# A change to a kernel

A Trainium2 kernel in raw Bass. Each change is traced through the code before it is run; then its result is given, and at the end why.

## The inputs

The reference program's inputs, by name, type and shape:

~~~text
x: float32 [16, 128, 256]
ctx_2048: float32 [16, 128, 256]
mask_BxSxS2_ff0: float32 [16, 128, 128]
g_xattn: float32 [4]
g_ffn: float32 [4]
L0_xattn_Wq: float32 [512, 256]
L0_xattn_Wk: float32 [256, 64]
L0_xattn_Wv: float32 [256, 64]
L0_xattn_Wsk: float32 [256, 64]
L0_xattn_Wsv: float32 [256, 64]
L0_xattn_Wo: float32 [256, 256]
L0_ffn_router_w: float32 [8, 256]
L0_ffn_w1: float32 [8, 256, 128]
L0_ffn_w2: float32 [8, 256, 128]
L0_ffn_w3: float32 [8, 128, 256]
L1_xattn_gamma: float32 []
L1_ffn_gate_w: float32 [8, 256]
L1_ffn_expert_w: float32 [8, 256, 256]
L1_ffn_expert_b: float32 [8, 256]
L2_xattn_wq: float32 [256, 256]
L2_xattn_bq: float32 [256]
L2_xattn_wk: float32 [256, 256]
L2_xattn_bk: float32 [256]
L2_xattn_wv: float32 [256, 256]
L2_xattn_bv: float32 [256]
L2_xattn_wo: float32 [256, 256]
L2_xattn_bo: float32 [256]
L2_ffn_factors: float32 [8, 256, 256]
L2_ffn_bias: float32 [256]
L3_ffn_w12: float32 [8, 256, 256]
L3_ffn_w3: float32 [8, 256, 128]
L3_ffn_router_w: float32 [8, 256]
L3_ffn_expert_bias: float32 [8]
L3_ffn_sw1: float32 [1024, 256]
L3_ffn_sw2: float32 [1024, 256]
L3_ffn_sw3: float32 [256, 1024]
~~~

## The kernel

This version passes the check below. Parts that the changes do not touch are left out, as marked.

~~~python
import numpy as np
from contextlib import ExitStack
import concourse.bass as bass
from concourse import mybir
F32 = mybir.dt.float32
BF16 = mybir.dt.bfloat16
F32R = mybir.dt.float32r
U32 = mybir.dt.uint32
I32 = mybir.dt.int32
ALU = mybir.AluOpType
ACT = mybir.ActivationFunctionType
AX = mybir.AxisListType
NB = 16
T = 128
C = 256
NC = C // 128
# ... lines 17 to 34 left out
TOP_E = 8
# ... lines 36 to 40 left out
    def __init__(self, sem, per, credit=0, base=0):
        self.sem, self.per, self.credit = sem, per, base + credit
        self.given = credit
    def at(self, item, k):
        return item * self.per + (k + self.credit)
def bass_program(nc, a, out, n_stages=8):
    ctx = ExitStack()
    with ctx:
# ... lines 49 to 55 left out
        def bank(n, k=1):
            return psum[:, 512 * n:512 * (n + k)]
        x = sb("x", [128, NB, C])
        ident = sb("ident", [128, 128])
# ... lines 60 to 66 left out
        x_done = Flag(sem("x_done"), 1)
# ... lines 68 to 72 left out
        xn = sb("xn", [128, 2, 2, C])
# ... lines 74 to 127 left out
        lg = sb("lg", [128, 2, TOP_E])
# ... lines 129 to 190 left out
        def over(at, name, shape, dt=F32):
# ... lines 192 to 301 left out
        LN = [("stats", 1, 0), ("mv", 1, 0), ("veps", 1, 0), ("rstd", 1, 0), ("xn", 1, 0)]
        stage_flags(0, [
            ("ctx_loaded0", 16, 0), ("ctx_loaded1", 16, 0),
            ("stats", 1, 0), ("mv", 1, 0), ("veps", 1, 0), ("rstd", 1, 0), ("xn", 1, 0), ("xnT_psum", 1, 0), ("xnT", 1, 0),
# ... lines 306 to 310 left out
        def ff_flags(s):
            names = LN + [("xnT_psum", 1, 0), ("xnT", 1, 0), ("y", {3: 4, 5: 1, 7: 8}[s], 4 if s == 7 else 0),
# ... lines 313 to 315 left out
            else:
                names += [("lg_psum", 1, 0), ("lg", 1, 1), ("xnTh", 1, 0), ("xnTl", 1, 0)]
# ... lines 318 to 322 left out
        STEPS_R = 13
# ... lines 324 to 335 left out
        R7 = Flag(route.sem, 18, 0, STEPS_R * (NB // 2))
# ... lines 337 to 370 left out
        ends[0] = (x_done.sem, NB)
# ... lines 372 to 375 left out
        for n, s in enumerate((2, 4, 6)):
            ends[s] = (x_done.sem, NB * (n + 2))
# ... lines 378 to 409 left out
        def front_stats(dve, t):
            sl = 2 + t % 2
            dve.wait_ge(x_done.sem, t + 1)
# ... lines 413 to 432 left out
        def front_transpose(pe, t):
# ... lines 434 to 438 left out
            for c in range(NC):
                o = nc.tensor.transpose(bank(0)[:, 256 + 128 * c:256 + 128 * (c + 1)], xn1[:, t % 4, 128 * c:128 * (c + 1)], ident[:])
# ... lines 441 to 622 left out
        def ln_apply(s, dve, b, i4, out_):
            F = lambda n: f[s, n]
            dve.wait_ge(F("rstd").sem, F("rstd").at(b, 1))
            nc.vector.tensor_scalar(out_, x[:, b], mv[:, i4, 0:1], rstd[:, i4], ALU.subtract, ALU.mult).then_inc(F("xn").sem, 1)
        def rstd_step(st, pool):
            F = lambda n: f[st, n]
            def rs(b, s):
                pool.wait_ge(F("mv").sem, F("mv").at(b, 1))
                plain(pool)
                nc.gpsimd.tensor_scalar(veps[:, s], mv[:, s, 1:2], EPS_LN, None, ALU.add).then_inc(F("veps").sem, 1)
                pool.wait_ge(F("veps").sem, F("veps").at(b, 1))
                nc.gpsimd.tensor_tensor(rstd[:, s], veps[:, s], minus_half[:], ALU.pow).then_inc(F("rstd").sem, 1)
            return rs
        def pool_stage(st, pool):
            rs = rstd_step(st, pool)
            step = 4 if st % 2 else 2
            with pool.Fori(0, NB // step) as i:
                for u in range(step):
                    rs(i * step + u, u)
# ... lines 642 to 653 left out
        def pipeline(eng, first, body, last, ahead=1, n_items=NB):
            first()
            body(None, 0, ahead, 0, ahead // 2, 0)
            loops = (n_items - 1 - ahead) // 2
            with eng.Fori(0, loops) as i:
                for u in range(2):
                    body(i * 2 + u, i * 2 + (u + 1), i * 2 + (u + 1 + ahead), (u + 1) % 2, i + (1 + u + ahead) // 2, i + (1 + u) // 2)
            for b in range(2 * loops + 1, n_items):
                n = b + ahead if b + ahead < n_items else None
                body(b - 1, b, n, b % 2, n and n // 2, b // 2)
            last(n_items - 1, (n_items - 1) % 2)
# ... lines 665 to 667 left out
        def among(b):
            return not isinstance(b, int) or 0 <= b < NB
        def s0_dve(dve):
# ... lines 671 to 698 left out
            def update(p):
                wait("y", p, 1)
                V.scalar_tensor_tensor(x[:, p], bank(2)[:, 0:C], gates[:, 0:1], x[:, p], ALU.mult, ALU.add).then_inc(x_done.sem, 1)
# ... lines 702 to 711 left out
            def body(i, s, half_i):
# ... lines 713 to 727 left out
                if among(m):
                    if isinstance(i, int) and i == 0:
# ... lines 730 to 742 left out
                if among(m):
                    ln_apply(0, dve, m, s, xn[:, s, 0])
# ... lines 745 to 779 left out
        def s0_act(act):
# ... lines 781 to 790 left out
            def body(i, s, half_i):
# ... lines 792 to 795 left out
                if i == NB + 2:
                    act.wait_ge(x_done.sem, NB)
# ... lines 798 to 816 left out
                if among(m):
                    wait("xnT_psum", m, 1)
# ... lines 819 to 835 left out
        def s0_pe(pe):
# ... lines 837 to 840 left out
            def known(b, k=0):
                return not isinstance(b, int) or b > 0 or k > 0
            def transpose_xn(m, s):
                wait("xn", m, 1)
                if known(m):
                    wait("qkv", m - 1, 2)
                for c in range(NC):
                    t = nc.tensor.transpose(bank(0)[:, 128 * c:128 * (c + 1)], xn[:, s, 0, 128 * c:128 * (c + 1)], ident[:])
                t.then_inc(F("xnT_psum").sem, 1)
# ... lines 850 to 871 left out
            def scores(b, s, k):
                if known(b, k):
                    wait("mx", b, k)
                plain(pe)
                fill = SCORE_FILLS[k]
                w, m = QUERY_WINDOWS[fill[0][0]][1], len(fill)
                mk = MASK_AT[fill[0][0]]
                for e in range(2):
                    h = slice(64 * e, 64 * e + 64)
                    MM(bank(4 + e)[:, 0:m * w].rearrange("p (u w) -> p u w", w=w), ohq0[h], mskq[h, mk:mk + w].unsqueeze(1).to_broadcast([64, m, w]), start=True, stop=False, skip_group_check=True)
                for u, (qb, j) in enumerate(fill):
                    k0 = QUERY_WINDOWS[qb][0]
                    for e in range(2):
                        h = slice(64 * e, 64 * e + 64)
                        t = MM(bank(4 + e)[:, u * w:(u + 1) * w], qTs[s][h, j, qb].rearrange("p g q -> p (g q)"), kTs[s][h, j, k0:k0 + w], start=False, stop=True, skip_group_check=True)
                t.then_inc(F("sq").sem, 1)
# ... lines 888 to 916 left out
            def body(i, s, half_i):
# ... lines 918 to 921 left out
                if among(b):
                    if isinstance(i, int) and i == 0:
# ... lines 924 to 926 left out
                    scores(b, s, 0)
# ... lines 928 to 932 left out
                if among(pp):
                    wait("pvc", pp, 1)
                    if known(pp):
                        pe.wait_ge(x_done.sem, pp)
                    for g in range(G0):
                        t = nc.tensor.transpose(bank(2)[:, 128 * g:128 * (g + 1)], bc_sb[:, 128 * g:128 * (g + 1)], ident[:])
                    t.then_inc(F("pvT").sem, 1)
                if among(b):
                    scores(b, s, 1)
# ... lines 942 to 945 left out
                if among(pp):
                    wait("on", pp, 1)
                    for c in range(NC):
                        t = nc.tensor.transpose(bank(2)[:, C + 128 * c:C + 128 * (c + 1)], o_n[:].rearrange("p q h -> p (q h)")[:, 128 * c:128 * (c + 1)], ident[:])
                    t.then_inc(F("oT_psum").sem, 1)
                if among(b):
                    scores(b, s, 2)
# ... lines 953 to 960 left out
                if among(b):
                    scores(b, s, 3)
# ... lines 963 to 973 left out
                if among(b):
                    scores(b, s, 4)
                if among(n):
                    if isinstance(i, int) and i == -1:
# ... lines 978 to 980 left out
                    if among(pp):
                        pe.wait_ge(x_done.sem, pp + 1)
# ... lines 983 to 996 left out
        def s0_pool(pool):
            F = lambda n: f[0, n]
            P = nc.gpsimd
            rs = rstd_step(0, pool)
# ... lines 1001 to 1019 left out
            def place_values(b, s):
                if not isinstance(b, int) or b >= 2:
# ... lines 1022 to 1033 left out
            def body(i, s, half_i):
# ... lines 1035 to 1037 left out
                if among(m):
                    rs(m, s)
# ... lines 1040 to 1073 left out
        def s4_weight_quant(dve, i):
# ... lines 1075 to 1095 left out
            else:
                t = V.tensor_scalar(diag[:, n], ident[:], sc[:, 1:2], None, ALU.mult)
# ... lines 1098 to 1121 left out
        def ff_front_dve(st, dve, p, s):
            ff_stats(st, dve, p, s)
            ff_apply(st, dve, p, s)
        def ff_stats(st, dve, p, s):
            F = lambda n: f[st, n]
            for u in range(2):
                nc.vector.bn_stats(stats[:, 2 * s + u], x[:, 2 * p + u]).then_inc(F("stats").sem, 1)
            for u in range(2):
                dve.wait_ge(F("stats").sem, F("stats").at(2 * p + u, 1))
                plain(dve)
                nc.vector.bn_aggr(mv[:, 2 * s + u], stats[:, 2 * s + u]).then_inc(F("mv").sem, 1)
        def ff_apply(st, dve, p, s):
            for u in range(2):
                ln_apply(st, dve, 2 * p + u, 2 * s + u, xn[:, s, u])
        def ff_front_pe(st, pe, p, s):
            F = lambda n: f[st, n]
            pe.wait_ge(F("xn").sem, F("xn").at(2 * p + 1, 1))
            for c in range(NC):
                for u in range(2):
                    t = nc.tensor.transpose(bank(0)[:, 256 * c + 128 * u:256 * c + 128 * (u + 1)], xn[:, s, u, 128 * c:128 * (c + 1)], ident[:])
            t.then_inc(F("xnT_psum").sem, 1)
        def ff_front_act(st, act, p, s):
            F = lambda n: f[st, n]
            act.wait_ge(F("xnT_psum").sem, F("xnT_psum").at(p, 1))
            nc.scalar.copy(xnT[:, s], bank(0).rearrange("p (c t) -> p c t", c=NC)).then_inc(F("xnT").sem, 1)
            if st != 5:
                nc.scalar.copy(xnTh[:, s], bank(0).rearrange("p (c t) -> p c t", c=NC)).then_inc(F("xnTh").sem, 1)
        def router_pe(st, pe, p, s):
            F = lambda n: f[st, n]
            pe.wait_ge(F("xnT").sem, F("xnT").at(p, 1))
            pe.wait_ge(F("lg").sem, F("lg").at(p, 0))
# ... lines 1153 to 1160 left out
        def router_step(st, dve, p, s, k):
# ... lines 1162 to 1165 left out
            src = sel8 if st == 7 else lg
            if k == 0:
                dve.wait_ge(F("lg_psum").sem, F("lg_psum").at(p, 1))
                V.tensor_copy(lg[:], bank(1)[:, 0:16].rearrange("p (u e) -> p u e", u=2)).then_inc(F("lg").sem, 1)
                return
            if k == 1:
                dve.wait_ge(F("lg").sem, F("lg").at(p, 1))
# ... lines 1173 to 1222 left out
        def router_act(st, act, p):
            F = lambda n: f[st, n]
            if st == 7:
                act.wait_ge(F("lg").sem, F("lg").at(p, 1))
                nc.scalar.activation(th[:], lg[:], ACT.Tanh, scale=0.5).then_inc(F("tanh").sem, 1)
            else:
                act.wait_ge(F("route").sem, F("route").at(p, 2))
                nc.scalar.activation(th[:, :, 0:1], dl[:], ACT.Tanh, scale=0.5).then_inc(F("tanh").sem, 1)
        GROUP_TILES = (0, 8, 12, 4)
        WAY_PAIRS = (4, 5, 6, 7)
        HALF = 4
        R_STEPS = {"first": range(0, 4), "hot": range(4, 8), "weights": range(8, 14), "rows": range(14, 18)}
        WAY_STATS = {(0, 2): 4, (0, 5): 5, (1, 3): 6, (1, 6): 7}
        WAY_APPLY = {(0, 4): 4, (0, 7): 5, (1, 5): 6, (1, 7): 7}
        WAY_TRANSPOSE = {(0, 5): 4, (1, 0): 5, (1, 6): 6, (2, 0): 7}
        WAY_LOGITS = {(0, 6): 4, (1, 1): 5, (1, 7): 6, (2, 1): 7}
        WAY_LOGITS_COPY = {(0, 7): 4, (1, 2): 5, (1, 7): 6, (2, 2): 7}
        PAIR_STATS = {(0, 0): 1, (1, 0): 2, (1, 7): 3, (3, 0): 4, (4, 0): 5, (5, 0): 6, (6, 0): 7}
        TANH = {(0, 4): 0, (1, 2): 1, (2, 2): 2, (2, 4): 3}
        ROUTE = {(0, 5): (0, "first"), (0, 6): (0, "hot"), (0, 7): (0, "weights"), (1, 0): (0, "rows"),
                 (1, 3): (1, "first"), (1, 4): (1, "hot"), (1, 5): (1, "weights"), (1, 6): (1, "rows"),
                 (2, 3): (2, "first"), (2, 4): (2, "hot"), (2, 5): (2, "weights"), (2, 6): (2, "rows"),
                 (2, 7): (3, "first"), (3, 0): (3, "hot"), (3, 1): (3, "weights"), (3, 2): (3, "rows")}
        PLACES = {(0, 7): 0, (1, 5): 1, (2, 5): 2, (3, 1): 3}
        SCATTER_AT = ((8, 10, 12, 13), (16, 17, 19, 21), (22, 23, 24, 25))
# ... lines 1248 to 1253 stand in the diff
            r = way_pos(n)
            for u in range(2):
                nc.vector.bn_stats(statsR[:, r, u], x[:, 2 * n + u]).then_inc(r7_stats.sem, 1)
            for u in range(2):
                dve.wait_ge(r7_stats.sem, r7_stats.at(r, u + 1))
                nc.vector.bn_aggr(mvR[:, r, u], statsR[:, r, u]).then_inc(r7_mv.sem, 1)
        def way_rstd(pool, n):
            r = way_pos(n)
            P = nc.gpsimd
            pool.wait_ge(r7_mv.sem, r7_mv.at(r, 2))
            P.tensor_scalar(vepsR[:], mvR[:, r, :, 1:2], EPS_LN, None, ALU.add).then_inc(r7_rstd.sem, 1)
            pool.wait_ge(r7_rstd.sem, r7_rstd.at(r, 1))
            P.tensor_tensor(rstdR[:, r], vepsR[:], minus_half[:].unsqueeze(1).to_broadcast([128, 2, 1]), ALU.pow).then_inc(r7_rstd.sem, 1)
            pool.wait_ge(r7_rstd.sem, r7_rstd.at(r, 2))
            for u in range(2):
                P.tensor_scalar(nmrR[:, r, u], mvR[:, r, u, 0:1], rstdR[:, r, u], -1.0, ALU.mult, ALU.mult).then_inc(r7_rstd.sem, 1)
        def way_apply(act, n):
            r = way_pos(n)
            act.wait_ge(r7_rstd.sem, r7_rstd.at(r, 4))
            for u in range(2):
                nc.scalar.activation(xnR[:, r, u], x[:, 2 * n + u], ACT.Identity, scale=rstdR[:, r, u], bias=nmrR[:, r, u]).then_inc(r7_xn.sem, 1)
        def way_transpose(pe, n):
# ... lines 1276 to 1279 left out
            for c in range(NC):
                for u in range(2):
                    o = nc.tensor.transpose(bank(1)[:, 256 * c + 128 * u:256 * c + 128 * (u + 1)], xnR[:, r, u, 128 * c:128 * (c + 1)], ident[:])
# ... lines 1283 to 1304 left out
        def pair_logits(pe, n):
            F = lambda k: f[7, k]
            pe.wait_ge(F("xnTh").sem, F("xnTh").at(n, 1))
            for u in range(2):
                for c in range(NC):
                    o = nc.tensor.matmul(bank(0)[:, 8 * u:8 * u + 8], xnT[:, n % 2, c, T * u:T * (u + 1)], wr[:, 2, c], start=(c == 0), stop=(c == NC - 1))
            o.then_inc(F("lg_psum").sem, 1)
        def pair_logits_copy(dve, n):
# ... lines 1313 to 1317 left out
            nc.vector.tensor_copy(lgq[:, gi % 2, u:u + 2], bank(0)[:, 0:16].rearrange("p (u e) -> p u e", u=2)).then_inc(F("lg").sem, 1)
        def group_tanh(act, gi):
            T0 = GROUP_TILES[gi]
            for n in (T0 // 2, T0 // 2 + 1):
                fl, k = (f[7, "lg"], n) if n < HALF else (r7_lg, way_pos(n))
                act.wait_ge(fl.sem, fl.at(k, 1))
            if gi:
                act.wait_ge(R7.sem, R7.at(gi - 1, 1))
            nc.scalar.activation(thq[:], lgq[:, gi % 2], ACT.Tanh, scale=0.5).then_inc(th7.sem, 1)
        def group_places(pe, gi):
            last = (1, 2, 3, 3)[gi]
            pe.wait_ge(f[7, "lg"].sem, f[7, "lg"].at(last, 1))
            pe.wait_ge(R7.sem, R7.at(gi, 8))
# ... lines 1331 to 1336 left out
        def group_step(dve, gi, k):
# ... lines 1338 to 1341 left out
            if gi or k:
                dve.wait_ge(R7.sem, R7.at(gi, k))
# ... lines 1344 to 1390 left out
            o.then_inc(R7.sem, 1)
        def group_scatter(pool, gi, tiles=range(4), slots=()):
            T0 = GROUP_TILES[gi]
            pool.wait_ge(R7.sem, R7.at(gi, 18))
            plain(pool)
            for u in tiles:
                if u < len(slots):
                    pool.wait_ge(f[7, "h"].sem, f[7, "h"].at(0, slots[u]))
                    plain(pool)
                n = (T0 + u) // 2
                src = xnD[:, n, u % 2] if n < HALF else xnR[:, way_pos(n), u % 2]
                for k in range(2):
                    pool.indirect_dma_start(out=xs[:], out_offset=bass.IndirectOffsetOnAxis(ap=rows_u[:, T0 + u, k:k + 1], axis=0),
                                            in_=src, in_offset=None).then_inc(scattered[u], 16)
        def group_count(dve):
            dve.wait_ge(place7.sem, place7.at(3, 1))
            with nc.allow_low_precision(reason="counts of at most 16"):
                nc.vector.tensor_reduce(earlier[:], hot2[:].rearrange("p t e -> p e t"), axis=AX.X, op=ALU.add).then_inc(count_psum, 1)
        def group_count_pe(pe):
            pe.wait_ge(count_psum, 3)
            pe.wait_ge(r7_lg.sem, r7_lg.at(3, 1))
            nc.tensor.matmul(bank(1)[:, 0:8], onesb[:], earlier[:], start=True, stop=True, skip_group_check=True).then_inc(count_psum, 1)
        def s7_pe(pe):
# ... lines 1414 to 1429 stand in the diff
                    o = bank(2 + j % UP_RING)[:, 256 * v:256 * (v + 1)]
                    for c in range(NC):
                        k = UP + 512 * j + 256 * c + 128 * v
                        wh, wl = w7h[:, k:k + 128], w7l[:, k:k + 128]
                        MM(o, wh, xnTh[:, b % 2, c], start=(c == 0), stop=False)
                        MM(o, wh, xnTl[:, b % 2, c], start=False, stop=False)
                        t = MM(o, wl, xnTh[:, b % 2, c], start=False, stop=(c == NC - 1))
                t.then_inc(F("up").sem, 1)
            def down(b, i):
                pe.wait_ge(F("hl").sem, F("hl").at(b, i + 1))
                if i == 0:
                    pe.wait_ge(F("acc").sem, F("acc").at(b, -1))
                k = DOWN + C * i
                wh, wl = w7h[:, k:k + C], w7l[:, k:k + C]
                for u in range(2):
                    o = bank(6 + b % 2)[:, C * u:C * (u + 1)]
                    hh, hl = (h[:, i % 4, T * u:T * (u + 1)] for h in (hTh, hTl))
                    MM(o, hh, wh, start=(i == 0 and u == 0), stop=False, skip_group_check=True)
                    MM(o, hh, wl, start=False, stop=False, skip_group_check=True)
                    t = MM(o, hl, wh, start=False, stop=(i == 7), skip_group_check=True)
                t.then_inc(F("y").sem, 1)
# ... lines 1451 to 1457 stand in the diff
                    way_transpose(pe, WAY_TRANSPOSE[b, j])
                if (b, j) in WAY_LOGITS:
                    way_logits(pe, WAY_LOGITS[b, j])
                if (b, j) in PLACES:
# ... lines 1462 to 1469 stand in the diff
                for j in range(8):
                    up(b, j)
                    if j >= DISTANCE:
                        down(b, j - DISTANCE)
                    elif b % HALF:
                        down(b - 1, 8 - DISTANCE + j)
                    fronts(b, j)
                if b % HALF == HALF - 1:
                    for i in range(8 - DISTANCE, 8):
                        down(b, i)
                if b == HALF - 1:
                    tiles_pe(pe, L7)
                    for fl in (L7.t_low, L7.u_h, L7.h_low, L7.d_out):
                        pe.wait_ge(fl.sem, fl.at(N_TILES, 0))
        def s7_act(act):
            F = lambda n: f[7, n]
            def high(b, i):
                act.wait_ge(F("h").sem, F("h").at(b, i + 1))
                nc.scalar.copy(hTh[:, i % 4], hTf[:, i % 4]).then_inc(F("hh").sem, 1)
            def fronts(b, j):
                n = b + 1
                if n < NB // 2 and j == (5 if n == HALF else 2):
                    ff_front_act(7, act, n, n % 2)
                if (b, j) in WAY_APPLY:
                    way_apply(act, WAY_APPLY[b, j])
                if (b, j) in WAY_TRANSPOSE:
# ... lines 1496 to 1502 stand in the diff
                    act.wait_ge(F("h").sem, F("h").at(b, j - 1))
                    nc.scalar.activation(sil[:, j % 2], bank(2 + j % UP_RING)[:, 0:256], ACT.Silu).then_inc(F("silu").sem, 1)
                    if j > 0:
                        high(b, j - 1)
                    elif b % HALF:
                        high(b - 1, 7)
                    fronts(b, j)
                if b % HALF == HALF - 1:
                    high(b, 7)
                if b == HALF - 1:
                    tiles_act(act, L7)
        def s7_dve(dve):
            F = lambda n: f[7, n]
            V = nc.vector
            def multiply(b, j):
                dve.wait_ge(F("silu").sem, F("silu").at(b, j + 1))
                dve.wait_ge(F("y").sem, F("y").at(b, j - 3))
                V.tensor_tensor(hTf[:, j % 4], sil[:, j % 2], bank(2 + j % UP_RING)[:, 256:512], ALU.mult).then_inc(F("h").sem, 1)
            def low(b, i):
                dve.wait_ge(F("hh").sem, F("hh").at(b, i + 1))
                V.tensor_tensor(hTl[:, i % 4], hTf[:, i % 4], hTh[:, i % 4].bitcast(F32), ALU.subtract).then_inc(F("hl").sem, 1)
            def add_shared(p):
                dve.wait_ge(F("y").sem, F("y").at(p, 8))
                if p >= 6:
# ... lines 1527 to 1537 stand in the diff
                COMBINE.setdefault((slot // 8, slot % 8), []).append(t)
# ... lines 1539 to 1547 stand in the diff
                    low_x(7, dve, n, n % 2)
                if n < HALF and j == 4:
                    pair_logits_copy(dve, n)
                if (b, j) in WAY_LOGITS_COPY:
                    way_logits_copy(dve, WAY_LOGITS_COPY[b, j])
                if (b, j) in ROUTE:
                    gi, part = ROUTE[b, j]
                    for k in R_STEPS[part]:
                        group_step(dve, gi, k)
                if (b, j) == (3, 3):
                    group_count(dve)
                for k in TABLE_AT.get((b, j), ()):
# ... lines 1560 to 1567 stand in the diff
                for j in range(8):
                    multiply(b, j)
                    if j > 0:
                        low(b, j - 1)
                    elif b % HALF:
                        low(b - 1, 7)
                    if b % HALF and j == DISTANCE:
                        add_shared(b - 1)
                    fronts(b, j)
                if b % HALF == HALF - 1:
                    low(b, 7)
                    add_shared(b)
# ... lines 1580 to 1609 stand in the diff
                if j < N_TILES:
                    sl = j % 8
                    if j >= 8:
                        sp.wait_ge(L.t_psum.sem, L.t_psum.at(j - 8, 1))
                    row = sp.value_load(table[0:1, 0, j:j + 1], min_val=0, max_val=TOP_E * REGION + (TOP_E - 1) * T)
                    sp.dma_start(L.xt[:, sl], xs[bass.ds(row, T)]).then_inc(xt_in[sl], 16)
            def store(j):
                sp.wait_ge(L.d_out.sem, L.d_out.at(j, 1))
                sp.dma_start(ys[T * j:T * (j + 1)], L.yt[:, j % 3]).then_inc(y_out[j % 3], 16)
            sp.wait_ge(table_ready, TABLE_STEPS + L.base * (TABLE_STEPS + RESULT_STEPS))
            for k in range(4):
                sp.wait_ge(scattered[k], 128 * (1 + L.base))
            for j in range(6):
                load(j)
            if L.st == 1:
                sp.dma_start(wq_n, a["w4n"].rearrange("p (w o c) -> p w o c", w=2, o=2)).then_inc(w_loaded[4], 16)
            for j in range(N_TILES):
                load(j + 6)
                store(j)
        def tiles_pe(pe, L):
            MM = nc.tensor.matmul
            def transposes(j):
# ... lines 1632 to 1637 left out
                for c in range(NC):
                    o = nc.tensor.transpose(bank(j % 2)[:, 128 * c:128 * (c + 1)], L.xt[:, sl, 128 * c:128 * (c + 1)], ident[:])
# ... lines 1640 to 1651 left out
            def transpose_h(j):
# ... lines 1653 to 1655 left out
                nc.tensor.transpose(bank(4 + j % 2)[:, 0:128], L.ht[:, j % 2], ident[:]).then_inc(L.h_psum.sem, 1)
# ... lines 1657 to 1720 left out
        def tiles_dve(dve, L):
# ... lines 1722 to 1734 left out
            for j in range(N_TILES + 1):
# ... lines 1736 to 1744 left out
                if L.st == 1 and n_stages > 4 and 10 <= j < 10 + 28:
# ... lines 1746 to 1763 left out
        def s3_pe(pe):
# ... lines 1765 to 1790 left out
            pipeline(pe, first, body, lambda p, s: None, n_items=NB // 2)
        def s3_act(act):
            def front(b, s):
                ff_front_act(3, act, b, s)
# ... lines 1795 to 1800 left out
            pipeline(act, first, lambda p, b, n, s, turn, turn_b: front(n, 1 - s) if n is not None else None, lambda p, s: None, n_items=NB // 2)
        def s3_dve(dve):
# ... lines 1803 to 1815 left out
            def body(p, b, n, s, turn, turn_b):
                acc = F("acc")
                router_done(3, dve, b)
                if n is not None:
                    ff_stats(3, dve, n, 1 - s)
# ... lines 1821 to 1837 left out
            pipeline(dve, first, body, lambda p, s: None, n_items=NB // 2)
        def s5_pe(pe):
# ... lines 1840 to 1849 left out
            pipeline(pe, lambda: ff_front_pe(5, pe, 0, 0), body, lambda p, s: None, n_items=NB // 2)
        def s5_act(act):
            with act.Fori(0, NB // 4) as i:
                for u in range(2):
                    ff_front_act(5, act, i * 2 + u, u)
        def s5_dve(dve):
# ... lines 1856 to 1860 left out
            def body(p, b, n, s, turn, turn_b):
                xs = x[:, bass.ds(2 * b, 2)]
                V.tensor_tensor(xs, xs, fb[:].unsqueeze(1).to_broadcast([128, 2, C]), ALU.add).then_inc(F("bias").sem, 1)
                if n is not None:
                    dve.wait_ge(F("xnT_psum").sem, F("xnT_psum").at(b, 1))
# ... lines 1866 to 1869 left out
            pipeline(dve, first, body, lambda p, s: None, ahead=2, n_items=NB // 2)
# ... lines 1871 to 1910 left out
        def normalise(V, eng, n, s):
# ... lines 1912 to 1915 left out
            V.tensor_scalar(xn[:, s, 0], x[:, n], mv[:, s, 0:1], rstd[:, s], ALU.subtract, ALU.mult).then_inc(f[2, "xn"].sem, 1)
        def operands(V, eng, n, s):
            fl, stored = f[2, "xn"], f[2, f"q_stored{s}"]
# ... lines 1919 to 1921 left out
            split3(V, eng, xn[:, s, 0], lambda r: xparts[:, s, r], xres[:], f[2, "parts"], n)
        def s2_pool(pool):
            F = lambda n: f[2, n]
            P = nc.gpsimd
            rs = rstd_step(2, pool)
# ... lines 1927 to 1929 left out
            def add(p):
                wait("on", p, 1)
                P.tensor_tensor(x[:, p], x[:, p], q_tmp[:], ALU.add).then_inc(x_done.sem, 1)
# ... lines 1933 to 1939 left out
            def body(i, s):
# ... lines 1941 to 1952 left out
                if inside(n):
                    rs(n, 1 - s)
# ... lines 1955 to 1963 left out
        def s2_dve(dve):
# ... lines 1965 to 1973 left out
            def scale(p, s):
                wait("rden", p, 1)
                if p > 0:
                    dve.wait_ge(x_done.sem, NB + p)
# ... lines 1978 to 1982 left out
            def body(i, s):
# ... lines 1984 to 1987 left out
                if inside(n):
                    if n >= 2:
                        wait("xn", n - 2, 1)
# ... lines 1991 to 2006 left out
            if n_stages > 4:
# ... lines 2008 to 2027 left out
        def s2_pe(pe):
# ... lines 2029 to 2032 left out
            def scores(b, k):
                if k < 2:
                    if b > 0:
                        wait("mx", b - 1, k + 3)
                else:
                    wait("mx", b, k - 1)
                if k == 0:
                    pe.wait_ge(q_in2[b % 3], b // 3 * 96 + 96)
                    pe.wait_ge(k_in2[b % 3], b // 3 * 96 + 96)
                qt, h0 = k // 2, 4 * (k % 2)
                for h in range(4):
                    t = MM(bank(4 - 4 * (k % 2), 2)[:, 256 * h:256 * (h + 1)], qop[0:96, b % 3, h0 + h, 128 * qt:128 * (qt + 1)], kop[b % 3][0:96, h0 + h], start=True, stop=True)
                t.then_inc(F("sq").sem, 1)
# ... lines 2046 to 2070 left out
            def body(i, s):
# ... lines 2072 to 2074 left out
                if inside(b):
                    scores(b, 2)
# ... lines 2077 to 2079 left out
                if inside(b):
                    scores(b, 3)
# ... lines 2082 to 2086 left out
                if inside(n):
                    scores(n, 0)
# ... lines 2089 to 2096 left out
                if inside(n):
                    scores(n, 1)
# ... lines 2099 to 2113 left out
        def s4_pool(pool):
            F = lambda n: f[4, n]
            P = nc.gpsimd
            rs = rstd_step(4, pool)
# ... lines 2118 to 2126 left out
            rs(0, 0)
            split(0, 0, 0, False)
            rs(1, 1)
            split(1, 1, 0, False)
            with pool.Fori(0, NB // 2 - 1) as i:
                for u in range(2):
                    rs(i * 2 + (u + 2), u)
                    split(i * 2 + (u + 2), u, i + 1)
        def s4_dve(dve):
# ... lines 2136 to 2139 left out
            def quantise(b, s):
                wait("xn", b, 1)
                quant(dve, xn[:, s, 0], qx[:], qsc[:, s], qt_f[:], F("quant"), b, 0)
# ... lines 2143 to 2163 left out
            def update(p, n):
# ... lines 2165 to 2172 left out
                V.tensor_tensor(x[:, p], x[:, p], q_tmp[:], ALU.add).then_inc(x_done.sem, 1)
            def first():
                ln_stats(4, dve, 0, None, 0)
                ln_apply(4, dve, 0, 0, xn[:, 0, 0])
                quantise(0, 0)
                scale(0, 0)
            def body(p, b, n, s, turn, turn_b):
# ... lines 2180 to 2186 left out
                if n is not None:
                    ln_apply(4, dve, n, 1 - s, xn[:, 1 - s, 0])
# ... lines 2189 to 2201 left out
            pipeline(dve, first, body, last)
        def s4_act(act):
# ... lines 2204 to 2241 left out
            pipeline(act, first, body, lambda p, s: (copy_values(p), copy_o(p)))
        def s4_pe(pe):
# ... lines 2244 to 2264 left out
            def transpose_q(b):
                wait("qdve", b, 3)
                qv = qpad[:].rearrange("p h d -> p (h d)")
                for g in range(4):
                    t = nc.tensor.transpose(bank(0)[:, 128 * g:128 * (g + 1)], qv[:, 128 * g:128 * (g + 1)], ident[:])
# ... lines 2270 to 2274 left out
            def values(p, s):
                ptv = PT[:, 0:2048].rearrange("p (r g q) -> p r g q", r=4, g=4)
                pe.wait_ge(x_done.sem, p + 2 * NB)
# ... lines 2278 to 2284 left out
            def transpose_values(p):
                wait("pvc", p, 1)
                plain(pe)
                for r in range(4):
                    t = nc.tensor.transpose(bank(3)[:, 128 * r:128 * (r + 1)], bc_sb[:, 128 * r:128 * (r + 1)], ident[:])
# ... lines 2290 to 2348 left out
            pipeline(pe, first, body, last)
# ... lines 2350 to 2362 left out
            with sp.Fori(0, NB // 2 - 1) as i:
                for u in range(2):
                    sp.wait_ge(F("s_psum").sem, F("s_psum").at(i * 2 + u, 1))
                    load_rows(i * 2 + (u + 2), u)
                    sp.wait_ge(F("w7_low").sem, F("w7_low").at(i * 2 + u, 1))
                    load_w(i * 2 + (u + 2), u)
                    sp.wait_ge(F("y").sem, F("y").at(i * 2 + u, 1))
                    load(i * 2 + (u + 2), u)
        sgm = PT[:, 5120:6144].rearrange("p (s n m) -> p s n m", s=2, n=2)
        def s6_dve(dve):
            F = lambda n: f[6, n]
            def norm(b, s):
                ln_stats(6, dve, b, None, s)
                ln_apply(6, dve, b, s, xn[:, s, 0])
            def first():
                norm(0, 0)
                norm(1, 1)
            def body(p, b, n, s, turn, turn_b):
# ... lines 2381 to 2390 stand in the diff
            with act.Fori(0, NB // 2) as i:
                for s in range(2):
                    b = i * 2 + s
                    act.wait_ge(F("s_psum").sem, F("s_psum").at(b, 1))
                    nc.scalar.activation(sgm[:, s], bank(2 + s).rearrange("p (n m) -> p n m", n=2), ACT.Sigmoid, scale=float(T) ** -0.5).then_inc(F("s").sem, 1)
                    act.wait_ge(F(f"w7_raw{s}").sem, F(f"w7_raw{s}").at(i, 16))
                    nc.scalar.copy(w7h[:, bass.ds(b * W7C, W7C)], w7_raw[:, s]).then_inc(F("w7_high").sem, 1)
        def s6_pe(pe):
            F = lambda n: f[6, n]
            MM = nc.tensor.matmul
            def scores(b, s, turn):
                pe.wait_ge(F("xn").sem, F("xn").at(b, 1))
                pe.wait_ge(F(f"rows_loaded{s}").sem, F(f"rows_loaded{s}").at(turn, 16))
                for n in range(2):
                    t = MM(bank(2 + s)[:, C * n:C * (n + 1)], xn[:, s, 0, 128 * n:128 * (n + 1)], cnat[:, s], start=True, stop=True)
                t.then_inc(F("s_psum").sem, 1)
# ... lines 2407 to 2419 stand in the diff
        def ctx_split(pool, fetch):
            def one(b, u, turn):
                first = isinstance(b, int) and b < 2
                last = isinstance(b, int) and b >= NB - 2
                pool.wait_ge(c_in[u], turn * 16 + 16)
                plain(pool)
                if not first:
                    pool.wait_ge(c_out[u], turn * 16)
                split3(nc.gpsimd, pool, cnat[:, u], lambda n: cparts[:, u, n], cres[:], c_parts, b)
                pool.wait_ge(c_parts.sem, c_parts.at(b, 4))
                pool.dma_start(kscr[b].rearrange("r p n -> p r n"), cparts[:, u]).then_inc(c_out[u], 16)
                if not last:
                    fetch(b + 2, u)
            return one
        @block.sync
        def _(sp):
            sp.dma_start(x[:, 0:2], a["x"][:, 0:2]).then_inc(loaded_x[0], 16)
            for t, name in ((w0x, "w0x"), (w0c, "w0c")):
# ... lines 2438 to 2451 left out
            if n_stages > 1:
                tiles_sp(sp, L1)
            if n_stages > 2:
# ... lines 2455 to 2458 left out
            if n_stages > 3:
                stage_over(sp, 3)
                sp.dma_start(factors, a["w5"]).then_inc(w_loaded[5], 16)
            if n_stages > 4:
# ... lines 2463 to 2465 left out
            if n_stages > 6:
                s6_sp(sp)
            if n_stages > 7:
                tiles_sp(sp, L7)
            done = sem("stored")
            for q in range(4):
                if n_stages == 8:
                    sp.wait_ge(f[7, "acc"].sem, f[7, "acc"].at(2 * q + 2, 0))
                    sp.wait_ge(combined7.sem, combined7.at(4 * q + 3, 1))
                else:
                    sp.wait_ge(*ends[n_stages - 1])
                sp.dma_start(out[:, 4 * q:4 * q + 4], x[:, 4 * q:4 * q + 4]).then_inc(done, 16)
            sp.wait_ge(done, 64)
        @block.scalar
        def _(act):
            for t, name in ((ident, "ident"), (gates, "gates")):
                act.dma_start(t[:], a[name]).then_inc(loaded_c, 16)
            for t, name in ((q_const, "q_const"), (k_const, "k_const"), (ohq0, "ohq0")):
                act.dma_start(t[:], a[name].bitcast(BF16)).then_inc(loaded_c, 16)
            act.dma_start(mxp0[:].rearrange("p q e r -> p (q e r)"), a["mxp0"].bitcast(BF16)).then_inc(loaded_c, 16)
            act.wait_ge(loaded_c, LOADS_0)
            A = nc.scalar
            A.activation(gates[:, 0:8], gates[:, 0:8], ACT.Tanh).then_inc(gates_ready, 1)
            for s in range(2):
                A.copy(q_parts[:, s, :, 48:64], q_const[:].rearrange("p (h r) -> p h r", h=H0))
                A.copy(k_parts[:, s, :, :, 48:64], k_const[:].rearrange("p (c h r) -> p c h r", c=2, h=HK0)).then_inc(gates_ready, 1)
            give(act, [(4, "p")])
            s0_act(act)
# ... lines 2494 to 2499 stand in the diff
                    prog()
        @block.vector
        def _(dve):
            V = nc.vector
            V.memset(minus_half[:], -0.5)
            V.memset(v0[:, 0], 0.0)
            V.memset(qpad[:], 0.0)
            V.memset(onesf[:], 1.0)
            V.memset(ones96[:], 1.0)
            V.memset(onesb[:], 1.0)
            V.memset(mxq4[:], 0.0)
            V.memset(dl[:], 0.0)
            V.memset(table[:], 0)
            V.memset(th[:], 0.0).then_inc(zero_ready, 1)
            dve.wait_ge(zero_ready, 2)
            for c, r0, m in ((0, 0, 128), (1, 0, 128), (2, 0, 128), (3, 0, 64), (4, 64, 32), (5, 96, 32)):
                for u in range(2):
                    V.memset(v0[r0:r0 + m, :, c].rearrange("p s (h w) -> p s h w", w=34)[:, :, 4 * u:4 * u + 4, 16 - 7 * u:17 - 7 * u], 1.0)
            give(dve, [(s, n) for s in (3, 5, 7) for n in ("h", "acc", "lg")])
# ... lines 2519 to 2521 left out
            V.tensor_copy(identb[:], ident[:])
# ... lines 2523 to 2529 left out
            if n_stages > 1:
# ... lines 2531 to 2533 left out
            if n_stages > 2:
                stage_over(dve, 2)
                s2_dve(dve)
            if n_stages > 3:
                stage_over(dve, 3)
                s3_dve(dve)
            if n_stages > 4:
                stage_over(dve, 4)
                V.tensor_copy(ident_r[:], ident[:]).then_inc(G.sem, 1)
# ... lines 2543 to 2545 left out
            if n_stages > 5:
# ... lines 2547 to 2550 left out
            if n_stages > 6:
                stage_over(dve, 6)
                s6_dve(dve)
            if n_stages > 7:
                stage_over(dve, 7)
                s7_dve(dve)
        @block.gpsimd
        def _(pool):
            P = nc.gpsimd
            P.memset(v0[:, 1], 0.0).then_inc(zero_ready, 1)
            pool.wait_ge(zero_ready, 2)
            P.memset(ebias[:].bitcast(F32), 0.0).then_inc(eb_split.sem, 1)
            def fetch(b, u):
                pool.dma_start(cnat[:, u], a["ctx"][:, b]).then_inc(c_in[u], 16)
            def bias_split():
                pool.wait_ge(eb_in, 16)
                split3(P, pool, eb_n[:], lambda r: eb_p[:, r], eb_r[:], eb_split, 0)
                pool.wait_ge(eb_split.sem, 5)
                pool.dma_start(escr.rearrange("r (p n) -> p r n", p=128), eb_p[:]).then_inc(eb_out, 16)
            def bias_rows():
                pool.wait_ge(eb_out, 16)
                for r in range(3):
                    pool.dma_start(ebias[32 * r:32 * r + 1], escr[r:r + 1]).then_inc(eb_loaded, 16)
            s0_pool(pool)
# ... lines 2575 to 2580 stand in the diff
                elif s == 2:
                    s2_pool(pool)
                elif s == 7:
                    s7_pool(pool)
                elif s == 4:
                    s4_pool(pool)
                    pool.wait_ge(w_loaded[5], 16)
                    fv = factors.rearrange("p (r c n) -> p r c n", r=8, c=NC)
                    P.tensor_copy(fsum, fv[:, 0]).then_inc(fsum_ready, 1)
                    for k in range(1, 8):
                        pool.wait_ge(fsum_ready, k)
                        P.tensor_tensor(fsum, fsum, fv[:, k], ALU.add).then_inc(fsum_ready, 1)
                else:
                    pool_stage(s, pool)
                if s == 3:
                    nc.gpsimd.memset(v4, 0.0).then_inc(v4_ready, 1)
                    pool.wait_ge(v4_ready, 1)
                    nc.gpsimd.memset(v4[:, :, :, 16:17], 1.0).then_inc(v4_ready, 1)
        @block.tensor
        def _(pe):
# ... lines 2601 to 2604 left out
            for s, prog in enumerate((None, lambda: tiles_pe(pe, L1), lambda: (s4_weights_pe(pe) if n_stages > 4 else None, s2_pe(pe)), lambda: s3_pe(pe), lambda: s4_pe(pe),
                                      lambda: s5_pe(pe), lambda: s6_pe(pe), lambda: s7_pe(pe))):
                if 0 < s < n_stages:
# ... lines 2608 to 2625 left out
def layouts(inp):
# ... lines 2627 to 2636 left out
    d["ident"] = np.eye(128, dtype=np.float32)
# ... lines 2638 to 2725 left out
~~~

## The check

Each version is built for the chip and then run in the instruction-level simulator with its race detector on. The run must end, and the outputs must be finite and agree with the reference within bounds. A version can fail by a data race, a semaphore race, a deadlock, NaN or inf, wrong values, a read of memory that it has not written, or a refusal by the build. The simulator fills memory that was never written with NaN and refuses most reads of bytes that still belong to an earlier tile. The race detector takes semaphore waits and drains, with what follows from them, as order. Queue order serves between TensorE's matmuls and transposes, except in the row-tile case below; on another engine it does not order a compute instruction's write after an earlier compute instruction's read, whatever the distance. It also counts as data races, when nothing orders them, two engines on one PSUM bank and 32-partition quadrant, reads included; two matmuls from different row tiles of one tiling mode into one bank and quadrant; and two Pool instructions in which different Q7 cores both read or both write the same 16 partitions, the cores being counted from each operand's start partition. A wait on an engine's compute instruction covers its earlier compute instructions. Most reads of SBUF or PSUM bytes last written under another tensor's name are refused, padding included.

## Change 1, to the kernel above

~~~diff
--- before.py
+++ after.py
@@ -1248,6 +1248,28 @@
         TABLE_AT = {(3, 5): range(0, 5), (3, 6): range(5, TABLE_STEPS)}
         def pair_xn(n):
             return xnD[:, n] if n < HALF else xn[:, n % 2]
+        def pair_slot(n):
+            return (n + 1) % 2
+        def pair_stats(dve, n):
+            ff_stats(7, dve, n, pair_slot(n))
+        def pair_apply(dve, n):
+            for u in range(2):
+                ln_apply(7, dve, 2 * n + u, 2 * pair_slot(n) + u, pair_xn(n)[:, u])
+        def pair_rstd(pool, n):
+            rs = rstd_step(7, pool)
+            for u in range(2):
+                rs(2 * n + u, 2 * pair_slot(n) + u)
+        def pair_transpose(pe, n):
+            F = lambda k: f[7, k]
+            pe.wait_ge(F("xn").sem, F("xn").at(2 * n + 1, 1))
+            if n == 1:
+                pe.wait_ge(F("lg").sem, F("lg").at(0, 1))
+            elif 2 <= n <= HALF:
+                pe.wait_ge(R7.sem, R7.at((0, 1, 3)[n - 2], 15))
+            for c in range(NC):
+                for u in range(2):
+                    o = nc.tensor.transpose(bank(0)[:, 256 * c + 128 * u:256 * c + 128 * (u + 1)], pair_xn(n)[:, u, 128 * c:128 * (c + 1)], ident[:])
+            o.then_inc(F("xnT_psum").sem, 1)
         def way_pos(n):
             return WAY_PAIRS.index(n)
         def way_stats(dve, n):
@@ -1414,16 +1436,6 @@
             F = lambda n: f[7, n]
             MM = nc.tensor.matmul
             UP, DOWN = TOP_E * UNIT, TOP_E * UNIT + 4096
-            def pair_transpose(n):
-                pe.wait_ge(F("xn").sem, F("xn").at(2 * n + 1, 1))
-                if n == 1:
-                    pe.wait_ge(F("lg").sem, F("lg").at(0, 1))
-                elif 2 <= n <= HALF:
-                    pe.wait_ge(R7.sem, R7.at((0, 1, 3)[n - 2], 15))
-                for c in range(NC):
-                    for u in range(2):
-                        o = nc.tensor.transpose(bank(0)[:, 256 * c + 128 * u:256 * c + 128 * (u + 1)], pair_xn(n)[:, u, 128 * c:128 * (c + 1)], ident[:])
-                o.then_inc(F("xnT_psum").sem, 1)
             def up(b, j):
                 pe.wait_ge(F("h").sem, F("h").at(b, j - UP_RING + 1))
                 for v in range(2):
@@ -1451,7 +1463,7 @@
             def fronts(b, j):
                 n = b + 1
                 if n < NB // 2 and j == (5 if n == HALF else 2):
-                    pair_transpose(n)
+                    pair_transpose(pe, n)
                 if n < HALF and j == 3:
                     pair_logits(pe, n)
                 if (b, j) in WAY_TRANSPOSE:
@@ -1462,8 +1474,6 @@
                     group_places(pe, PLACES[b, j])
                 if (b, j) == (3, 4):
                     group_count_pe(pe)
-            pair_transpose(0)
-            pair_logits(pe, 0)
             for b in range(NB // 2):
                 pe.wait_ge(F("xnT").sem, F("xnT").at(b, 1))
                 pe.wait_ge(F("xnTl").sem, F("xnTl").at(b, 1))
@@ -1496,7 +1506,6 @@
                     way_copy(act, WAY_TRANSPOSE[b, j])
                 if (b, j) in TANH:
                     group_tanh(act, TANH[b, j])
-            ff_front_act(7, act, 0, 0)
             for b in range(NB // 2):
                 for j in range(8):
                     act.wait_ge(F("up").sem, F("up").at(b, j + 1))
@@ -1527,11 +1536,6 @@
                     dve.wait_ge(combined7.sem, combined7.at(2 * p + 1, 1))
                 V.scalar_tensor_tensor(x[:, 2 * p:2 * p + 2], bank(6 + p % 2).rearrange("p (u c) -> p u c", u=2), gates[:, 7:8], x[:, 2 * p:2 * p + 2],
                                        ALU.mult, ALU.add).then_inc(F("acc").sem, 1)
-            def pair_stats(n):
-                ff_stats(7, dve, n, n % 2)
-            def pair_apply(n):
-                for u in range(2):
-                    ln_apply(7, dve, 2 * n + u, 2 * (n % 2) + u, pair_xn(n)[:, u])
             COMBINE = {}
             for t in range(NB):
                 slot = 8 * HALF + 4 + 8 * t // 5
@@ -1539,9 +1543,9 @@
             def fronts(b, j):
                 n = b + 1
                 if (b, j) in PAIR_STATS:
-                    pair_stats(PAIR_STATS[b, j])
+                    pair_stats(dve, PAIR_STATS[b, j])
                 if n < NB // 2 and j == (4 if n == HALF else 1):
-                    pair_apply(n)
+                    pair_apply(dve, n)
                 if (b, j) in WAY_STATS:
                     way_stats(dve, WAY_STATS[b, j])
                 if n < NB // 2 and j == (6 if n == HALF else 3):
@@ -1560,8 +1564,6 @@
                     front_table(dve, k, bank(1)[:, 0:8], 1)
                 for t in COMBINE.get((b, j), ()):
                     combine7(dve, t)
-            pair_stats(0)
-            pair_apply(0)
             low_x(7, dve, 0, 0)
             pair_logits_copy(dve, 0)
             for b in range(NB // 2):
@@ -1580,30 +1582,25 @@
                 if b == HALF - 1:
                     tiles_dve(dve, L7)
         def s7_pool(pool):
-            rs = rstd_step(7, pool)
-            def pair_rstd(n):
-                for u in range(2):
-                    rs(2 * n + u, 2 * (n % 2) + u)
-            pair_rstd(0)
-            pair_rstd(1)
+            pair_rstd(pool, 1)
             way_rstd(pool, 4)
             way_rstd(pool, 5)
-            pair_rstd(2)
+            pair_rstd(pool, 2)
             group_scatter(pool, 0, (0, 1), SCATTER_AT[0])
             way_rstd(pool, 6)
             group_scatter(pool, 0, (2, 3), SCATTER_AT[0])
             way_rstd(pool, 7)
-            pair_rstd(3)
+            pair_rstd(pool, 3)
             group_scatter(pool, 1, range(4), SCATTER_AT[1])
             group_scatter(pool, 2, range(4), SCATTER_AT[2])
-            pair_rstd(4)
+            pair_rstd(pool, 4)
             group_scatter(pool, 3)
             for k in range(3):
                 pool.wait_ge(y_out[k], L7.stored(N_TILES // 3))
             pool.wait_ge(table_ready, 2 * (TABLE_STEPS + RESULT_STEPS))
             for t in range(NB):
                 if t in (1, 7, 12):
-                    pair_rstd({1: 5, 7: 6, 12: 7}[t])
+                    pair_rstd(pool, {1: 5, 7: 6, 12: 7}[t])
                 gather(pool, t, got7, combined7)
         def tiles_sp(sp, L):
             def load(j):
@@ -2381,10 +2378,15 @@
                 if n is not None:
                     dve.wait_ge(F("s_psum").sem, F("s_psum").at(b, 1))
                     norm(n, s)
+                if n_stages > 7 and isinstance(b, int) and b == NB - 2:
+                    pair_apply(dve, 0)
                 dve.wait_ge(F("w7_high").sem, F("w7_high").at(b, 1))
                 nc.vector.tensor_tensor(w7l[:, bass.ds(b * W7C, W7C)], w7_raw[:, s], w7h[:, bass.ds(b * W7C, W7C)].bitcast(F32), ALU.subtract).then_inc(F("w7_low").sem, 1)
                 dve.wait_ge(F("y").sem, F("y").at(b, 1))
                 nc.vector.scalar_tensor_tensor(x[:, b], bank(4 + s)[:, 0:C], gates[:, 3:4], x[:, b], ALU.mult, ALU.add).then_inc(x_done.sem, 1)
+                if n_stages > 7 and isinstance(b, int) and b == NB - 3:
+                    dve.wait_ge(x_done.sem, 3 * NB + 2)
+                    pair_stats(dve, 0)
             pipeline(dve, first, body, lambda p, s: None, ahead=2)
         def s6_act(act):
             F = lambda n: f[6, n]
@@ -2407,13 +2409,15 @@
             def body(p, b, n, s, turn, turn_b):
                 if n is not None:
                     scores(n, 1 - s, turn)
+                elif n_stages > 7:
+                    pair_transpose(pe, 0)
                 pe.wait_ge(F(f"ctx_loaded{s}").sem, F(f"ctx_loaded{s}").at(turn_b, 16))
                 pe.wait_ge(F("s").sem, F("s").at(b, 1))
                 pe.wait_ge(x_done.sem, b + (3 * NB - 1))
                 for n in range(2):
                     t = MM(bank(4 + s)[:, 0:C], ctxT[:, s, n], sgm[:, s, n], start=(n == 0), stop=(n == 1))
                 t.then_inc(F("y").sem, 1)
-            pipeline(pe, lambda: scores(0, 0, 0), body, lambda p, s: None)
+            pipeline(pe, lambda: scores(0, 0, 0), body, lambda p, s: None if n_stages == 7 else pair_logits(pe, 0))
         c_in = [sem("c_in0"), sem("c_in1")]
         c_parts = Flag(sem("c_parts"), 4)
         c_out = [sem("c_out0"), sem("c_out1")]
@@ -2494,6 +2498,8 @@
             for s, prog in enumerate((None, lambda: tiles_act(act, L1), lambda: s2_act(act), lambda: s3_act(act), lambda: s4_act(act),
                                       lambda: s5_act(act), lambda: s6_act(act), lambda: s7_act(act))):
                 if 0 < s < n_stages:
+                    if s == 7:
+                        ff_front_act(7, act, 0, 0)
                     stage_over(act, s)
                     if s == 1:
                         act.wait_ge(loaded_later, LOADS_1)
@@ -2575,6 +2581,8 @@
             fetch(0, 0)
             fetch(1, 1)
             for s in range(1, n_stages):
+                if s == 7:
+                    pair_rstd(pool, 0)
                 stage_over(pool, s)
                 if s == 1:
                     s1_pool(pool, ctx_split(pool, fetch), bias_split, bias_rows)
~~~

### Trace

1. The hunks, in order.
- 1248: `pair_slot`, `pair_stats`, `pair_apply`, `pair_rstd` and `pair_transpose` become shared helpers. The small tensors `stats`, `mv`, `veps`, `rstd` now use half `(n + 1) % 2`; `xnD`, `xn` and bank 0 are indexed as before.
- 1414, 1451: the local `pair_transpose` goes and its call gains `pe`.
- 1462: `pair_transpose(0)` and `pair_logits(pe, 0)` leave `s7_pe`.
- 1496: `ff_front_act(7, act, 0, 0)` leaves `s7_act`.
- 1527, 1539, 1560: the DVE local helpers and the pair 0 calls go.
- 1580: Pool calls the shared helper; pair 0 leaves `s7_pool`.
- 2381: `s6_dve` gains `pair_apply(dve, 0)` at b = 14 and, at b = 13, a wait on `x_done` plus `pair_stats(dve, 0)`.
- 2407: `s6_pe` gains `pair_transpose(pe, 0)` where `n` is None, and `pair_logits(pe, 0)` in `last`.
- 2494, 2575: ACT's front and Pool's `pair_rstd(pool, 0)` stand before `stage_over` of stage 7.

2. When do the two new DVE pieces run? `pipeline(dve, ..., ahead=2)` has loops = (16-1-2)//2 = 6. Body 0 is static, the Fori covers b = 1..12, and b = 13, 14, 15 are Python ints with n = 15, None, None. The tests for 13 and 14 therefore hold once each and never inside the Fori. Body 0 also has an int b, but 0 matches neither.

3. Does `pair_stats(dve, 0)` read finished data? It reads x[:, 0] and x[:, 1]. `ends` sets x_done to 16, 32, 48 and 64 after stages 0, 2, 4 and 6, so item b of stage 6 brings it to 49+b. The wait `3 * NB + 2` is 50, which covers items 0 and 1. All stage 6 increments of x_done come from DVE, so they arrive in one order. This read is ordered by a semaphore and does not lean on the DVE queue, which the Trainium skill's VectorE page says is not enough for a read after a write.

4. Can the small tensors collide? Stage 6 uses halves through `norm(n, s)` and `pool_stage`, where `step` is 2, so its slots are 0 and 1. Pair 0 has `pair_slot(0)` = 1, so slots 2 and 3. `pool_stage` with step 4 already reaches slot 3 in the odd stages, so the index fits. The old parity would have used slots 0 and 1. Older Pool reads of mv slots 2 and 3 date from stage 5, where each `ln_apply` waits for the matching `rstd`, after those reads.

5. What of the next users? Pair 1 takes slots 0 and 1. DVE rewrites `mv` there at (0, 0) of stage 7, after `ln_apply` of item 15 waited for `rstd`, which follows Pool's mv read. Pool rewrites `rstd[:, 0]` only after `mv` of tile 2, a DVE instruction after the last `ln_apply` of stage 6. Pair 2 returns to slots 2 and 3: its `mv` increments follow `pair_apply(0)` on DVE, so Pool's wait covers the old `rstd` reads. Later pairs alternate exactly as before with the halves exchanged.

6. Could flags of stages 6 and 7 disturb each other if they use one semaphore with a base? The definitions of `stage_flags` are left out. For DVE, the last stage 6 `stats` and `mv` increments are in norm(15, 1) at the start of body 13, before `pair_stats`. The last stage 6 `xn` increment is there too, before body 14. Pool's `pair_rstd(pool, 0)` follows all of `pool_stage(6)`. Thus even with shared names, each count grows in stage order and an `at` with a base keeps its meaning.

7. Does the chain on PE close into a cycle? `pipeline(pe, ...)` has ahead 1, loops = 7, Fori b = 1..14, then b = 15 with n None. So `pair_transpose(pe, 0)` runs once, in body 15, and waits for `xn` at(1, 1) = second tile. DVE supplies that at body 14, before its y(14) wait. DVE in turn needs `rstd` from Pool, which needs `mv` from the end of DVE body 13. That body needs y(13), made by PE body 13. PE body 14 needs `x_done` 14+47 = 61, DVE item 12. ACT needs s_psum(15), issued by PE in body 14. Nothing DVE does through `pair_apply` needs PE body 15. No cycle.

8. ACT and the end of PE: `ff_front_act(7, act, 0, 0)` follows the whole of `s6_act` and waits for `xnT_psum` from PE body 15. `pair_logits(pe, 0)` in `last` waits for `xnTh` at(0, 1), which ACT gives without stage_over. PE has already given y(15), so DVE reaches x_done 64. All engines can then pass stage 7's boundary. With n_stages == 7, `last` yields None, the `elif` is false, and the front is outside `0 < s < n_stages`.

9. Bank conflicts? Stage 6 writes banks 2+s and 4+s; the pair front writes bank 0 only. Transposes fill bank 0, then ACT makes two copies from it, and only after `xnTh` does PE write `bank(0)[:, 0:16]`. DVE reads those logits in `pair_logits_copy` after stage_over. The body of `low_x` is left out, but its order against `pair_logits(0)` in the old code also came from flags, not from the moved place. `pair_logits` needs `start=True` at c = 0 for each u: group u=0 is complete before u=1 clears the bank bits, so the PSUM rule about a second `first_mm` does no harm.

10. Are operands legal? Pool touches only `mv`, `veps`, `rstd` and `minus_half`, all used by its earlier stages, so no PSUM. Transposes take `xnD` F32 with the same `ident`. `wr[:, 2]` is read earlier than before; its load wait is in left-out lines, while the PE has already used the router in stage 3. Nothing new is allocated.

11. Are the destinations free during stage 6? `xnT[:, 0]` was read in stage 5 and `xnTh[:, 0]` in stage 3; ACT is past stage_over of stage 6. Stage 6 printed lines do not name either. `xnD[:, 0]` is written at body 14, while `w7_raw`, `cnat`, `ctxT` and `sgm` = PT[:, 5120:6144] are still live. Its declaration is among the left-out lines, so an overlap cannot be shown or excluded. No printed line puts it over those buffers.

12. Last consumers of pair 0: `up(0, j)` waits for `xnT` and `xnTl`, and `pair_transpose(pe, 1)` waits for `lg` at(0, 1). `low_x(7, dve, 0, 0)` and `pair_logits_copy(dve, 0)` remain in `s7_dve`, so each wait keeps its producer. Pair 0's scatter reads `xnD` behind R7 steps, later than the transposes.

13. Weighing: no printed line shows a race, cycle or missing producer. The riskiest new access is the write of `xnD[:, 0]` and of the xnT buffers inside stage 6, whose placement is unseen. The riskiest visible one is the `stats`/`mv`/`rstd` use next to the live stage 6 pipeline, kept in slots of its own by `return (n + 1) % 2`. The forecast is a pass.

Verdict before the run: it passes the check (chance of passing: 77 in 100).

### Result

The version passed the check. It also gave the right result on a Trainium2 chip.

## Why change 1 passed

A near version deadlocked:

~~~text
DeadlockException: Deadlock detected!
simulate(): machine quiescent with 25 timeline(s) still parked — deadlock:
  Core 0: ACT waits for PE, PE waits for ACT.
  The program has branches, so an instruction said to be still to come may never run.
  Core 0: ACT is stuck at I-3173 (TensorCopy, kernel.py:1146): xnT_psum (Sem133) is 32 and must be >= 33. PE I-19354 (Matmult, kernel.py:1271) would add 1, but comes 46 instructions after I-19302, where PE is stuck; 6 more instructions would add to it.
  Core 0: PE is stuck at I-19302 (Matmult, kernel.py:1332): xnTh (Sem218) is 8 a
~~~

From that version to this one:

~~~diff
--- before.py
+++ after.py
@@ -2410,4 +2410,6 @@
                 if n is not None:
                     scores(n, 1 - s, turn)
+                elif n_stages > 7:
+                    pair_transpose(pe, 0)
                 pe.wait_ge(F(f"ctx_loaded{s}").sem, F(f"ctx_loaded{s}").at(turn_b, 16))
                 pe.wait_ge(F("s").sem, F("s").at(b, 1))
@@ -2416,6 +2418,4 @@
                     t = MM(bank(4 + s)[:, 0:C], ctxT[:, s, n], sgm[:, s, n], start=(n == 0), stop=(n == 1))
                 t.then_inc(F("y").sem, 1)
-                if n_stages > 7 and isinstance(b, int) and b == NB - 2:
-                    pair_transpose(pe, 0)
             pipeline(pe, lambda: scores(0, 0, 0), body, lambda p, s: None if n_stages == 7 else pair_logits(pe, 0))
         c_in = [sem("c_in0"), sem("c_in1")]
~~~

The easiest place to break is pair 0's transpose, moved into `s6_pe`. `ff_front_act(7, act, 0, 0)` waits for its `xnT_psum`, and `pair_logits(pe, 0)` waits for the `xnTh` that ACT then gives. The transpose must be emitted exactly once, before the logits.

PE uses `ahead=1`, so `loops = (n_items - 1 - ahead) // 2` is 7 and the `Fori` covers b = 1 to 14. Item 15 is unrolled, and only there is `n` None. `elif n_stages > 7:` under `if n is not None:` therefore emits `pair_transpose(pe, 0)` once. Its input comes from DVE body 14, which does not need PE body 15.

The near version guarded it with `isinstance(b, int) and b == NB - 2`. On PE, 14 lies in the `Fori`, where `b` is not an int, so nothing was emitted. The message fits: `xnT_psum` is 32, from stages 0, 3 and 5 (16 + 8 + 8), and must be 33. `xnTh` is 8, from stage 3. The instruction that would add, 46 later, is likely pair 1's transpose; with "6 more" it makes seven, pairs 1 to 7, so pair 0 is missing. ACT and PE wait for each other.

The same test works in `s6_dve` because `ahead=2` leaves 13, 14 and 15 unrolled. This rule comes from the code.

The trace in hindsight. The forecast was right. Step 7 decided it: PE has 7 loops, `Fori` b = 1 to 14, "then b = 15 with n None", so the transpose is emitted once and before `pair_logits`. Step 2's count for DVE, 6 loops with 13 to 15 unrolled, also recounts. Steps 9, 10 and 11 rested partly on left-out lines: the body of `low_x`, the load of `wr[:, 2]`, and where `xnD` lies. The pass settles these as far as the check goes, and the chip gave the right result too.

To carry over. When work is moved into a software-pipelined loop behind a test on a Python item number, work out from that engine's own `ahead` which items are unrolled, and check that the guarded producer is emitted once before its waiters.
